# A change to a kernel

A Trainium2 kernel in Tile for eight cores. Each change is traced through the code before it is run; then its result is given, and at the end why.

## The inputs

From the reference program:

~~~python
kernel_name = 'mk_sandwich_d1_jaxref_r4_f5bb2b'
~~~

The reference program's inputs, by name, type and shape, before any split over the cores:

~~~text
L0_attn_x: bfloat16 [8, 512, 256]
L0_attn_Wqk_t: bfloat16 [256, 256]
L0_attn_Wv_t: bfloat16 [256, 256]
L0_attn_Wo_t: bfloat16 [256, 256]
L0_attn_tau_t: bfloat16 [16, 1, 1]
L0_attn_Wqk_c: bfloat16 [256, 256]
L0_attn_Wv_c: bfloat16 [256, 256]
L0_attn_Wo_c: bfloat16 [256, 256]
L0_attn_tau_c: bfloat16 [8, 1, 1]
L0_attn_ln1_w: bfloat16 [256]
L0_attn_ln1_b: bfloat16 [256]
L0_attn_ln2_w: bfloat16 [256]
L0_attn_ln2_b: bfloat16 [256]
L0_attn_gamma1: bfloat16 [256]
L0_attn_gamma2: bfloat16 [256]
L0_ffn_w_router: bfloat16 [256, 8]
L0_ffn_w1: bfloat16 [8, 256, 1024]
L0_ffn_b1: bfloat16 [8, 1024]
L0_ffn_w2: bfloat16 [8, 1024, 256]
L0_ffn_b2: bfloat16 [8, 256]
~~~

## The kernel

This version passes the check below. Parts that the changes do not touch are left out, as marked.

~~~python
import concourse.bass as bass
from concourse import mybir
from concourse.libnrt import TRN2_NUM_CORES_PER_NODE as NODE
from concourse.libnrt import PhysicalAddress, get_dma_mask_from_physical, logical_to_physical_core_id
BF = mybir.dt.bfloat16
F = mybir.dt.float32
U32 = mybir.dt.uint32
I16 = mybir.dt.int16
I32 = mybir.dt.int32
ET = mybir.EngineType
A = mybir.AluOpType
AF = mybir.ActivationFunctionType
X = mybir.AxisListType.X
EPS = 1e-5
NSB = 8
WHY = "counts of this core's 512 tokens, bounded by construction"
def phys(logical, node):
    return logical_to_physical_core_id(logical, node, trn_type="TRN2")
def mask(src, dst, node):
    return get_dma_mask_from_physical(phys(src, node), phys(dst, node))
def input_shard_spec():
    return {"L0_attn_x": (("core_a", "core_b", "hbm"), None, None)}
def kernel(tc, ins, outs):
    nc = tc.nc
    def behind(inst, prev):
        tc.add_manual_dep(inst.ins, prev.ins.name, mybir.DependencyInfo(mybir.DependencyClass.NoSync, mybir.DependencyReason.DATA))
    with tc.tile_pool(name="cp", bufs=1) as cp, tc.tile_pool(name="sp", bufs=2) as sp:
        ap_cm = tc.tile_pool(name="ap", bufs=2)
        wp = ap_cm.__enter__()
        pp_cm = tc.tile_pool(name="pp", bufs=1, space=bass.MemoryType.PSUM)
        pp = pp_cm.__enter__()
        n_ps = [0]
        def big(dt=F):
            n_ps[0] += 1
            return pp.tile([128, 1024 if dt == F else 2048], dt, name=f"big{n_ps[0]}", tag="big", bufs=2)
        def one(tag, dt=F):
            n_ps[0] += 1
            return pp.tile([128, 512 if dt == F else 1024], dt, name=f"{tag}{n_ps[0]}", tag=tag, bufs=3 if tag == "sb" else 1)
        def mt(tag, dt=F):
            n_ps[0] += 1
            return mp.tile([128, 512 if dt == F else 1024], dt, name=f"m{tag}{n_ps[0]}", tag=tag, bufs={"s": 3, "g": 1, "Y": 4}[tag])
        def sm(dt=F):
            return mt("s", dt)
        x = cp.tile([128, 4, 256], BF, name="x")
        xv = ins["L0_attn_x"][0].rearrange("(p t) d -> p t d", t=4)
        nc.sync.dma_start(out=x[:, 0:2, :], in_=xv[:, 0:2, :])
        nc.scalar.dma_start(out=x[:, 2:4, :], in_=xv[:, 2:4, :])
        rows1 = cp.tile([4, 128], BF, name="rows1")
        rows = cp.tile([84, 128], BF, name="rows")
        tau_b = cp.tile([128, 16], BF, name="tau_b")
        def loadw(name, dst):
            nc.sync.dma_start(out=dst, in_=ins[name].rearrange("(k p) e -> p k e", p=128))
        def loadrow(dst, name):
            nc.sync.dma_start(out=dst, in_=ins[name].rearrange("(k p) -> k p", p=128))
        wt = wp.tile([128, 2, 512], BF, name="wt", bufs=1)
        nc.sync.dma_start(out=tau_b[:], in_=ins["L0_attn_tau_t"].rearrange("h a b -> (a b h)").partition_broadcast(128))
        loadw("L0_attn_Wqk_t", wt[:, :, 0:256])
        loadrow(rows1[0:2, :], "L0_attn_ln1_w")
        loadrow(rows1[2:4, :], "L0_attn_ln1_b")
        loadw("L0_attn_Wv_t", wt[:, :, 256:512])
        wr = cp.tile([128, 2, 8], BF, name="wr")
        loadw("L0_ffn_w_router", wr[:])
        gam = wp.tile([128, 2, 256], BF, name="gam", bufs=1)
        nc.sync.dma_start(out=gam[:, 0, :], in_=ins["L0_attn_gamma1"][:].partition_broadcast(128))
        wo_t = wp.tile([128, 2, 264], BF, name="wo_t", bufs=1)
        loadw("L0_attn_Wo_t", wo_t[:, :, 0:256])
        nc.sync.dma_start(out=gam[:, 1, :], in_=ins["L0_attn_gamma2"][:].partition_broadcast(128))
        wo_c = wp.tile([128, 2, 264], BF, name="wo_c", bufs=1)
        loadw("L0_attn_Wo_c", wo_c[:, :, 0:256])
        tauc_b = cp.tile([128, 8], BF, name="tauc_b")
        nc.sync.dma_start(out=tauc_b[:], in_=ins["L0_attn_tau_c"].rearrange("h a b -> (a b h)").partition_broadcast(128))
# ... lines 72 to 75 left out
        wqk_c = wp.tile([128, 2, 256], BF, name="wqk_c", bufs=1)
        loadw("L0_attn_Wqk_c", wqk_c[:])
        wv_c = wp.tile([128, 2, 256], BF, name="wv_c", bufs=1)
        loadw("L0_attn_Wv_c", wv_c[:])
        w1 = cp.tile([128, 8, 2, 1024], BF, name="w1")
        w2 = cp.tile([128, 8, 8, 256], BF, name="w2")
# ... lines 82 to 84 left out
        ident = cp.tile([128, 128], BF, name="ident")
        epst = cp.tile([128, 1], F, name="epst")
        eps2 = cp.tile([128, 1], F, name="eps2")
        wrm = wp.tile([128, 512], BF, name="wrm", bufs=1)
        qA = wp.tile([128, 4, 16, 32], BF, name="qA", bufs=1)
        qB = wp.tile([128, 4, 16, 32], BF, name="qB", bufs=1)
        V = wp.tile([128, 4, 16, 17], BF, name="V", bufs=1)
        onesF = wp.tile([128, 128], F, name="onesF", bufs=1)
        cmask = wp.tile([128, 128], F, name="cmask", bufs=1)
        iota8 = cp.tile([128, 4, 8], F, name="iota8")
        utri = cp.tile([128, 128], BF, name="utri")
        onesB = cp.tile([128, 128], BF, name="onesB")
        iota1 = cp.tile([128, 512], I16, name="iota1")
        every = cp.tile([128, 8, 4, 256], BF, name="every")
        xg = cp.tile([128, 2, 2, 1024], BF, name="xg")
        yeb = [cp.tile([128, 2, 1024], BF, name=f"ye{i}") for i in range(2)]
        mv0 = cp.tile([128, 4, 2], F, name="mv0")
        r0 = cp.tile([128, 4, 1], F, name="r0")
        r1 = cp.tile([128, 4, 1], F, name="r1")
        nm1 = cp.tile([128, 4, 1], F, name="nm1")
        st16 = cp.tile([128, 16], F, name="st16")
        vec1 = cp.tile([128, 4], F, name="vec1")
        vec = cp.tile([128, 84], F, name="vec")
        xh = wp.tile([128, 4, 256], BF, name="xh", bufs=1)
        xT = wp.tile([128, 2, 512], BF, name="xT", bufs=1)
        lnT = wp.tile([128, 2, 512], BF, name="lnT", bufs=1)
        sq_ = wp.tile([128, 4, 16, 16], F, name="sq_", bufs=1)
        q2 = cp.tile([128, 4, 16], F, name="q2")
        rem = cp.tile([128, 4, 16], F, name="rem")
        aT, bT = {}, {}
        bm = [wp.tile([128, 4, 512], BF, name=f"bm{i}", bufs=1) for i in range(2)]
        Xc = cp.tile([128, 4, 8], F, name="Xc")
        XR = cp.tile([128, 4, 8], F, name="XR")
        csb = cp.tile([128, 8], F, name="csb")
        tauc = cp.tile([128, 2], F, name="tauc")
        att = wp.tile([128, 4, 256], BF, name="att", bufs=1)
        wT = wp.tile([128, 2, 2, 256], BF, name="wT", bufs=1)
        wrc = wp.tile([128, 2, 8], BF, name="wrc", bufs=1)
        nm0 = cp.tile([128, 4, 1], F, name="nm0")
        attT = wp.tile([128, 2, 512], BF, name="attT", bufs=1)
        Y = []
        def Yv(t, n=256):
            return Y[t][:, 0:n]
        def tsl(t):
            return slice(t * 128, t * 128 + 128)
        with tc.manual_schedule(engines={ET.PE, ET.DVE, ET.Activation, ET.Pool}):
            nc.scalar.preload_act_table_set("natural_log_exp_and_others")
            nc.vector.memset(wrm[:], 0.0)
            nc.gpsimd.memset(ident[:], 1.0)
            nc.gpsimd.affine_select(out=ident[:], in_=ident[:], compare_op=A.is_equal, fill=0.0, base=0,
                                    pattern=[[-1, 128]], channel_multiplier=1)
            nc.gpsimd.memset(epst[:], EPS)
            nc.gpsimd.memset(eps2[:], EPS * EPS)
            nc.vector.memset(qA[:, :, :, 16:32], 0.0)
            nc.vector.memset(qA[:, :, :, 19:22], -0.5)
            nc.vector.memset(V[:, :, :, 16:17], 1.0)
            nc.gpsimd.memset(qB[:, :, :, 16:32], 0.0)
            nc.gpsimd.memset(qB[:, :, :, 16:19], -0.5)
            xv_ = big(BF)
            xps, vps = xv_[:, 0:1024], xv_[:, 1024:2048]
            scr = big()
            def warm0(n, cols=512):
                for _ in range(n):
                    nc.tensor.matmul(scr[:, 0:cols], lhsT=wrm[:, 0:128], rhs=wrm[:, 0:cols], start=True, stop=True)
            def xTt(t):
                for k in range(2):
                    nc.tensor.transpose(xps[:, k * 512 + t * 128 : k * 512 + t * 128 + 128], x[:, t, k * 128 : k * 128 + 128], ident[:])
            warm0(5)
            sts = [sp.tile([128, 6], F, name="st", tag="st", bufs=4) for _ in range(4)]
            for t in range(5):
# ... lines 155 to 158 left out
                if t == 2:
                    nc.vector.tensor_scalar(out=st16[:], in0=tau_b[:], scalar1=-0.25, scalar2=1e-30, op0=A.mult, op1=A.max)
                if t == 3:
                    nc.vector.scalar_tensor_tensor(out=st16[:], in0=tau_b[:], scalar=0.25, in1=st16[:], op0=A.mult, op1=A.max)
            nc.scalar.activation(st16[:], st16[:], AF.Ln)
            nc.scalar.activation(st16[:], st16[:], AF.Exp, scale=0.5)
# ... lines 165 to 169 left out
            nc.scalar.activation(r1[:], r1[:], AF.Exp, scale=-0.5)
            nc.vector.scalar_tensor_tensor(out=nm1[:], in0=mv0[:, :, 0:1], scalar=-1.0, in1=r1[:], op0=A.mult, op1=A.mult)
            nc.tensor.transpose(vps[:, 0:4], rows1[:], ident[0:4, 0:4])
            warm0(2)
            for k in range(2):
                wv_ = wt[:, k, 0:256].rearrange("p (h d) -> p h d", d=16)
                nc.gpsimd.tensor_tensor(out=wv_, in0=wv_, in1=st16[:].unsqueeze(2).to_broadcast([128, 16, 16]), op=A.mult)
            for i, w in enumerate((wo_t, wo_c)):
                for k in range(2):
                    nc.gpsimd.tensor_tensor(out=w[:, k, 0:256], in0=w[:, k, 0:256], in1=gam[:, i, :], op=A.mult)
            for t in (0, 2, 3):
                nc.vector.tensor_scalar(out=xh[:, t, :], in0=x[:, t, :], scalar1=r1[:, t, :], scalar2=nm1[:, t, :],
                                        op0=A.mult, op1=A.add)
            nc.scalar.activation(xh[:, 1, :], x[:, 1, :], AF.Identity, scale=r1[:, 1, :], bias=nm1[:, 1, :])
            nc.vector.tensor_copy(out=vec1[:], in_=vps[:, 0:4])
            lq = [one("sb", BF), one("sb", BF), one("sb", BF), one("sa", BF)]
            lps = [[lq[0][:, 0:256], lq[1][:, 0:256]], [lq[2][:, 0:256], lq[3][:, 0:256]]]
            for h in range(2):
# ... lines 188 to 192 left out
                nc.vector.tensor_scalar(out=lnT[:, 0, hs], in0=lps[h][0], scalar1=vec1[:, 0:1], scalar2=vec1[:, 2:3],
                                        op0=A.mult, op1=A.add)
                nc.scalar.activation(lnT[:, 1, hs], lps[h][1], AF.Identity, scale=vec1[:, 1:2], bias=vec1[:, 3:4])
                warm0(1)
            for k in range(2):
                nc.scalar.copy(out=xT[:, k, :], in_=xps[:, k * 512 : k * 512 + 512])
            def proj(ps, w, n):
                for t in range(4):
                    for k in range(2):
                        nc.tensor.matmul(ps[:, t * n : t * n + n], lhsT=lnT[:, k, t * 128 : t * 128 + 128], rhs=w[:, k, :],
                                         start=k == 0, stop=k == 1)
            pjt = {}
            def pq(g):
                return pjt[g].rearrange("p (t h d) -> p t h d", t=4, d=16)
            def projq(g):
                proj(pjt[g], wt[:, :, 64 * g : 64 * g + 64], 64)
            def hsl(g):
                return slice(4 * g, 4 * g + 4)
            def qsum(g):
                nc.vector.reduce_sum(out=q2[:, :, hsl(g)], in_=sq_[:, :, hsl(g), :], axis=X)
            def qsplit(g, n=1):
                hs = slice(4 * g, 4 * g + 4 * n)
                def col(q, i):
                    return q[:, :, hs, i : i + 1].rearrange("p t h o -> p t (h o)")
                nc.vector.tensor_copy(out=col(qA, 16), in_=q2[:, :, hs])
                nc.vector.tensor_copy(out=col(qB, 19), in_=q2[:, :, hs])
                nc.vector.tensor_tensor(out=rem[:, :, hs], in0=q2[:, :, hs], in1=col(qA, 16), op=A.subtract)
                nc.vector.tensor_tensor(out=col(qA, 17), in0=q2[:, :, hs], in1=col(qA, 16), op=A.subtract)
                nc.vector.tensor_tensor(out=col(qB, 20), in0=q2[:, :, hs], in1=col(qA, 16), op=A.subtract)
                nc.vector.tensor_tensor(out=col(qA, 18), in0=rem[:, :, hs], in1=col(qA, 17), op=A.subtract)
                nc.vector.tensor_tensor(out=col(qB, 21), in0=rem[:, :, hs], in1=col(qA, 17), op=A.subtract)
            def abT(g, act):
                ps = [one("sb", BF), one("sb", BF)]
                for j, src in enumerate((qA, qB)):
                    for t in range(4):
                        nc.tensor.transpose(ps[j][:, t * 128 : t * 128 + 128],
                                            src[:, t, 4 * g : 4 * g + 4, :].rearrange("p h d -> p (h d)"), ident[:])
                aT[g] = wp.tile([128, 512], BF, name="aT", tag="aT")
                bT[g] = wp.tile([128, 512], BF, name="bT", tag="bT")
                nc.vector.tensor_copy(out=aT[g][:], in_=ps[0][:, 0:512])
                if act:
                    nc.scalar.copy(out=bT[g][:, 256:512], in_=ps[1][:, 256:512])
                    nc.vector.tensor_copy(out=bT[g][:, 0:256], in_=ps[1][:, 0:256])
                else:
                    nc.vector.tensor_copy(out=bT[g][:], in_=ps[1][:, 0:512])
                    for hh in range(4):
                        eng = nc.vector if g == 1 and hh < 2 else nc.gpsimd
                        eng.tensor_copy(out=bm[g % 2][32 * hh : 32 * hh + 32, hh, :], in_=bT[g][32 * hh : 32 * hh + 32, :])
            for g in range(2):
                pjt[g] = one("sb")[:, 0:256]
                projq(g)
            nc.scalar.copy(out=qA[:, :, hsl(0), 0:16], in_=pq(0))
            nc.scalar.activation(sq_[:, :, hsl(0), :], qA[:, :, hsl(0), 0:16], AF.Square)
            nc.vector.tensor_copy(out=qB[:, :, hsl(0), 0:16], in_=pq(0))
            pj = one("sa")
            for g in (2, 3):
                pjt[g] = pj[:, 256 * (g - 2) : 256 * (g - 2) + 256]
                projq(g)
            vp = big()
            proj(vp, wt[:, :, 256:512], 256)
            wps_ = one("sb", BF)
            for i, w in enumerate((wo_t, wo_c)):
                for k in range(2):
# ... lines 256 to 259 left out
            qsplit(0)
            wTf = wT[:].rearrange("p i j d -> p (i j d)")
            nc.vector.tensor_copy(out=qA[:, :, hsl(1), 0:16], in_=pq(1))
            for t in range(4):
                nc.scalar.copy(out=V[:, t, :, 0:16], in_=vp[:, t * 256 : t * 256 + 256].rearrange("p (h d) -> p h d", d=16))
            nc.scalar.activation(r0[:], mv0[:, :, 1:2], AF.Ln, bias=epst[:])
            nc.scalar.activation(r0[:], r0[:], AF.Exp, scale=-0.5)
            abT(0, True)
            nc.gpsimd.memset(onesB[:], 1.0)
            def sqp(g):
                nc.gpsimd.tensor_tensor(out=sq_[:, :, hsl(g), :], in0=qA[:, :, hsl(g), 0:16], in1=qA[:, :, hsl(g), 0:16], op=A.mult)
            sqp(1)
            nc.gpsimd.memset(bm[1][:], 0.0)
            NU = 24
            PS, E = {}, {}
            def S(u):
                pr_, n = divmod(u, 3)
                g = pr_ // 2
                w = 512 if g == 0 or n else 256
                PS[u] = ps = big() if w == 512 else one("sb")
                if 2 <= u < 6:
                    nc.tensor.matmul(ps[:, 0:512], lhsT=ident[:], rhs=wrm[:], start=True, stop=True)
                for i in range(2):
                    hh = 2 * (pr_ % 2) + i
                    p = slice(32 * hh, 32 * hh + 32)
                    for jb, o, c0 in (((2, 0, 256),), ((0, 0, 0),), ((3, 384, 384), (1, 0, 128)))[n]:
                        if g == 0:
                            a_, b_ = aT[0][p, tsl(jb)], bT[0][p, c0:512]
                        else:
                            a_, b_ = aT[g][:, tsl(jb)], bm[g % 2][:, hh, c0:512]
                        nc.tensor.matmul(ps[:, w * i + o : w * i + o + 512 - c0], lhsT=a_, rhs=b_, start=True, stop=True)
            def ex(u):
                w = 512 if u % 3 else 256
                ps = PS[u][:].rearrange("p (i n) -> p i n", i=2)
                E[u] = wp.tile([128, 2, w], BF, name="E", tag=f"E{w}", bufs=6 if u % 3 else 3)
                nc.scalar.activation(E[u][:], ps[:, :, 0:w], AF.Exp, scale=2.0)
            def up(pr_, i, jb, ib):
                n, o = ((1, 128 * ib), (2, 128 * ib - 128), (0, 128 * ib - 256), (2, 384))[jb]
                return E[3 * pr_ + n][:, i, o : o + 128]
            lowb = {}
            def T(u):
                pr_, n = divmod(u, 3)
                blocks = [(i, a, b) for i in range(2) for a, b in (((2, 3),), ((0, 1), (0, 2), (0, 3)), ((1, 2), (1, 3)))[n]]
                ps = one("sb", BF) if u < NU - 1 else sm(BF)
                w = len(blocks) * 128
                Lt = wp.tile([128, w], BF, name="Lt", tag=f"L{w}", bufs=3)
                for q, (i, a, b) in enumerate(blocks):
                    nc.tensor.transpose(ps[:, q * 128 : q * 128 + 128], up(pr_, i, a, b), ident[:])
                    lowb[pr_, i, b, a] = Lt[:, q * 128 : q * 128 + 128]
                nc.vector.tensor_copy(out=Lt[:], in_=ps[:, 0:w])
            avt = {}
            def AV(pr_, half):
                g, hp = divmod(pr_, 2)
                if pr_ == 7 and half == 0:
                    avt[g] = sm()
                elif hp == 0 and half == 0:
                    avt[g] = one("sa")
                avv = avt[g][:, 0:272].rearrange("p (t h d) -> p t h d", t=4, h=4)
                for ib in ((0, 2), (3, 1))[half]:
                    for i in range(2):
                        for jb in range(4):
                            e = up(pr_, i, jb, ib) if jb <= ib else lowb[pr_, i, jb, ib]
                            nc.tensor.matmul(avv[:, ib, 2 * hp + i, :], lhsT=e, rhs=V[:, jb, 2 * pr_ + i, :],
                                             start=jb == 0, stop=jb == 3)
                if half == 0:
                    return
                av = avv[:, :, 2 * hp : 2 * hp + 2, :]
                rc = wp.tile([128, 4, 2, 1], F, name="rc", tag="rc")
                nc.vector.reciprocal(out=rc[:], in_=av[:, :, :, 16:17])
                c0 = g * 64 + hp * 32
                nc.vector.tensor_tensor(out=att[:, :, c0 : c0 + 32].rearrange("p t (h d) -> p t h d", h=2),
                                        in0=av[:, :, :, 0:16], in1=rc[:].to_broadcast([128, 4, 2, 16]), op=A.mult)
            def attT_(k):
                ps = sm(BF) if k else one("sb", BF)
                for t in range(4):
                    nc.tensor.transpose(ps[:, tsl(t)], att[:, t, k * 128 : k * 128 + 128], ident[:])
                nc.vector.tensor_copy(out=attT[:, k, :], in_=ps[:, 0:512])
            def yinit(t):
                Y.append(mt("Y"))
                nc.scalar.activation(Yv(t), x[:, t, :], AF.Identity, scale=r0[:, t, :], bias=nm0[:, t, :])
            def yacc(k, last=False):
                for t in range(4):
                    nc.tensor.matmul(Yv(t, 264), lhsT=attT[:, k, tsl(t)], rhs=wo_t[:, k, :], start=False, stop=last, skip_group_check=True)
            def chain(g):
                nc.vector.tensor_copy(out=qB[:, :, hsl(g), 0:16], in_=qA[:, :, hsl(g), 0:16])
                qsum(g)
                qsplit(g)
            def qnat(g):
                nc.vector.tensor_copy(out=qA[:, :, hsl(g), 0:16], in_=pq(g))
                sqp(g)
                nc.gpsimd.tensor_copy(out=qB[:, :, hsl(g), 0:16], in_=qA[:, :, hsl(g), 0:16])
            def router():
                ps = one("sb")
                for t in range(4):
                    for k in range(2):
                        nc.tensor.matmul(ps[:, t * 8 : t * 8 + 8], lhsT=xT[:, k, t * 128 : t * 128 + 128], rhs=wr[:, k, :],
                                         start=k == 0, stop=k == 1)
                for k in range(2):
                    nc.tensor.matmul(ps[:, 32:40], lhsT=onesB[:], rhs=wr[:, k, :], start=k == 0, stop=k == 1)
                nc.vector.tensor_copy(out=Xc[:].rearrange("p t e -> p (t e)"), in_=ps[:, 0:32])
                nc.vector.tensor_copy(out=csb[:], in_=ps[:, 32:40])
                nc.gpsimd.tensor_tensor(out=nm0[:], in0=mv0[:, :, 0:1], in1=r0[:], op=A.mult)
                nc.gpsimd.tensor_scalar(out=nm0[:], in0=nm0[:], scalar1=-1.0, scalar2=None, op0=A.mult)
                for j in range(2):
                    nc.vector.scalar_tensor_tensor(out=wrc[:, j, :], in0=csb[:], scalar=-1.0 / 256, in1=wr[:, j, :], op0=A.mult, op1=A.add)
                for t in range(4):
                    nc.gpsimd.tensor_scalar(out=XR[:, t, :], in0=csb[:], scalar1=mv0[:, t, 0:1], scalar2=None, op0=A.mult)
                nc.gpsimd.tensor_tensor(out=Xc[:], in0=Xc[:], in1=XR[:], op=A.subtract)
                nc.gpsimd.tensor_tensor(out=XR[:], in0=Xc[:], in1=r0[:].to_broadcast([128, 4, 8]), op=A.mult)
            def wext():
                ps = one("sb")
                for i in range(2):
                    for k in range(2):
                        for j in range(2):
                            o = i * 16 + k * 8
                            nc.tensor.matmul(ps[:, o : o + 8], lhsT=wT[:, i, j, k * 128 : k * 128 + 128], rhs=wrc[:, j, :],
                                             start=j == 0, stop=j == 1)
                for i, w in enumerate((wo_t, wo_c)):
                    nc.vector.tensor_copy(out=w[:, :, 256:264], in_=ps[:, i * 16 : i * 16 + 16].rearrange("p (k e) -> p k e", e=8))
            def consts1():
                for hh in range(4):
                    nc.vector.tensor_scalar(out=tauc[32 * hh : 32 * hh + 32, :], in0=tauc_b[32 * hh : 32 * hh + 32, hh:8:4],
                                            scalar1=2.0 * 512.0 ** -0.5, scalar2=None, op0=A.mult)
                nc.gpsimd.memset(onesF[:], 1.0)
                nc.gpsimd.memset(cmask[:], -1e30)
                for hh in range(4):
                    nc.gpsimd.memset(cmask[32 * hh : 32 * hh + 32, 32 * hh : 32 * hh + 32], 0.0)
                for e in range(8):
                    nc.gpsimd.memset(iota8[:, :, e : e + 1], float(e))
                nc.gpsimd.memset(utri[:], 1.0)
                nc.gpsimd.affine_select(out=utri[:], in_=utri[:], compare_op=A.is_gt, fill=0.0, base=0,
                                        pattern=[[1, 128]], channel_multiplier=-1)
                nc.gpsimd.iota(iota1[:], pattern=[[1, 512]], base=0, channel_multiplier=0)
                for i in range(2):
                    nc.gpsimd.memset(yeb[i][:], 0.0)
                nc.gpsimd.memset(xg[:, :, :, 512:1024], 0.0)
            def vecs():
                ps = one("sb", BF)
                nc.tensor.transpose(ps[:, 0:84], rows[:], ident[0:84, 0:84])
                nc.vector.tensor_copy(out=vec[:], in_=ps[:, 0:84])
            side = {
                0: [router, lambda: qnat(2)],
                1: [lambda: abT(1, False)],
                2: [lambda: qnat(3)],
                3: [lambda: qsum(2)],
                4: [lambda: qsum(3)],
                5: [lambda: qsplit(2, 2), lambda: nc.gpsimd.memset(bm[0][:], 0.0)],
                6: [lambda: abT(2, False)],
                9: [wext],
                11: [lambda: abT(3, False), consts1],
                15: [vecs],
                17: [lambda: attT_(0)],
            }
            S(0)
            S(1)
            ex(0)
            nc.vector.tensor_copy(out=wTf, in_=wps_[:])
            chain(1)
            avq = []
            for u in range(NU):
                if u + 1 < NU:
                    ex(u + 1)
                for v in ([u + 2] if u + 2 < 6 else []) + ([u + 3] if 6 <= u + 3 < NU else []):
                    S(v)
                if u == NU - 1:
                    pp_cm.__exit__(None, None, None)
                    mp_cm = tc.tile_pool(name="mp", bufs=1, space=bass.MemoryType.PSUM, reuse_waits="tile")
                    mp = mp_cm.__enter__()
                    for t in range(4):
                        yinit(t)
                    Y_ = mt("g")
                T(u)
                if avq:
                    AV(*avq.pop(0))
                if u % 3 == 2:
                    avq += [(u // 3, 0), (u // 3, 1)]
                for f in side.get(u, ()):
                    f()
            for t in range(4):
                nc.vector.memset(Y[t][:, 256:264], 0.0)
            AV(*avq.pop(0))
            AV(*avq.pop(0))
            yacc(0)
            gbw = sm()
            def warm(n, cols=512):
                for _ in range(n):
                    nc.tensor.matmul(gbw[:, 0:cols], lhsT=ident[:], rhs=wt[:, 0, 0:cols], start=True, stop=True, skip_group_check=True)
            warm(2)
            attT_(1)
            warm(2)
        def lntiles(name):
            return (cp.tile([128, 4, 2], F, name="mv" + name), cp.tile([128, 4, 1], F, name="r" + name),
                    cp.tile([128, 4, 1], F, name="nm" + name))
        def bn(src, mv, t):
            st = sp.tile([128, 6], F, name="st", tag="st", bufs=4)
            nc.vector.bn_stats(out=st[:], in_=src)
            nc.vector.bn_aggr(out=mv[:, t, :], in_=st[:])
        def rs(h, r, var, scale=1.0):
            hs = slice(2 * h, 2 * h + 2)
            nc.scalar.activation(r[:, hs, :], var[:, hs, :], AF.Ln, bias=epst[:], scale=scale)
            nc.scalar.activation(r[:, hs, :], r[:, hs, :], AF.Exp, scale=-0.5)
        def neg(h, nmr, mean, r):
            hs = slice(2 * h, 2 * h + 2)
            nc.vector.scalar_tensor_tensor(out=nmr[:, hs, :], in0=mean[:, hs, :], scalar=-1.0, in1=r[:, hs, :], op0=A.mult, op1=A.mult)
        lcT = wp.tile([128, 2, 512], BF, name="lcT", bufs=1)
        qc = wp.tile([128, 4, 256], BF, name="qc", bufs=1)
        GI = wp.tile([128, 2, 128], F, name="GI", bufs=1)
        vT = wp.tile([128, 2, 512], BF, name="vT", bufs=1)
        L = wp.tile([128, 2, 128], F, name="L", bufs=1)
        nmx = cp.tile([128, 2], F, name="nmx")
        Pc = wp.tile([128, 2, 128], BF, name="Pc", bufs=1)
        den = cp.tile([128, 2], F, name="den")
        PW = wp.tile([128, 2, 264], BF, name="PW", bufs=1)
# ... lines 473 to 475 left out
        lgs = wp.tile([128, 4, 8], F, name="lgs", bufs=1)
        mc = wp.tile([128, 4, 8], F, name="mc", bufs=1)
        mx = cp.tile([128, 4, 8], F, name="mx")
        mi = cp.tile([128, 4, 8], U32, name="mi")
        x1 = cp.tile([128, 4, 256], F, name="x1")
        zh = cp.tile([128, 4, 256], BF, name="zh")
        ss = cp.tile([128, 4, 2, 2, 8], BF, name="ss")
        sf = cp.tile([128, 4, 2, 8], F, name="sf")
        mif = cp.tile([128, 4, 2], F, name="mif")
        nmc = cp.tile([128, 4, 1], F, name="nmc")
        v4 = cp.tile([128, 4, 1], F, name="v4")
        pr = cp.tile([128, 4, 8], F, name="pr")
        ps_ = cp.tile([128, 4, 1], F, name="ps_")
        gw = cp.tile([128, 4, 2], F, name="gw")
        cnti = cp.tile([1, 32], I32, name="cnti")
        cntf = cp.tile([1, 32], F, name="cntf")
        gg = cp.tile([128, 4, 2], F, name="gg")
        sq = ss[:].rearrange("p t a j e -> p t a (j e)")
        def regs(lo, engines, mn, mx_):
            return nc.values_load_multi_w_load_instructions(cnti[0:1, lo : lo + 8], engines=engines, min_val=mn, max_val=mx_,
                                                            skip_runtime_bounds_check_because=WHY)[1]
        shp = {}
        def shapes(key, eng, et):
            vals = regs(8, [et], 1, 512)
            shp[key] = [eng.shape_register(e) for e in range(8)]
            for e0 in range(0, 8, 4):
                eng.move_shape(shp[key][e0 : e0 + 4], [[(1, vals[e])] for e in range(e0, e0 + 4)])
        ALL = {ET.PE, ET.DVE, ET.Activation}
        with tc.manual_schedule(engines=ALL):
            yacc(1, True)
            warm(5)
            def stats(mv):
                sts = [sp.tile([128, 6], F, name="st", tag="st", bufs=4) for _ in range(4)]
                for t, ag in ((0, ()), (1, (0, 1)), (2, ()), (3, ())):
                    nc.vector.bn_stats(out=sts[t][:], in_=Yv(t))
                    for a in ag:
                        nc.vector.bn_aggr(out=mv[:, a, :], in_=sts[a][:])
                return lambda: [nc.vector.bn_aggr(out=mv[:, a, :], in_=sts[a][:]) for a in (2, 3)]
            aggr23 = stats(mv2)
            rs(0, r2, mv2[:, :, 1:2])
            neg(0, nm2, mv2[:, :, 0:1], r2)
            aggr23()
            tpp = [sm(BF), sm(BF)]
            def norm2(t):
                if t % 2 == 0:
                    nc.vector.tensor_scalar(out=xh[:, t, :], in0=Yv(t), scalar1=mv2[:, t, 0:1], scalar2=r2[:, t, :],
                                            op0=A.subtract, op1=A.mult)
                else:
                    nc.scalar.activation(xh[:, t, :], Yv(t), AF.Identity, scale=r2[:, t, :], bias=nm2[:, t, :])
                for k in range(2):
                    nc.tensor.transpose(tpp[k][:, tsl(t)], xh[:, t, k * 128 : k * 128 + 128], ident[:])
            def evac2(h):
                nc.vector.tensor_scalar(out=lcT[:, 0, h * 256 : h * 256 + 256], in0=tpp[0][:, h * 256 : h * 256 + 256], scalar1=vec[:, 64:65],
                                        scalar2=vec[:, 66:67], op0=A.mult, op1=A.add)
                nc.scalar.activation(lcT[:, 1, h * 256 : h * 256 + 256], tpp[1][:, h * 256 : h * 256 + 256], AF.Identity, scale=vec[:, 65:66],
                                     bias=vec[:, 67:68])
            def qk2(h):
                qps = sm()
                for i in range(2):
                    for k in range(2):
                        nc.tensor.matmul(qps[:, i * 256 : i * 256 + 256], lhsT=lcT[:, k, tsl(2 * h + i)], rhs=wqk_c[:, k, :],
                                         start=k == 0, stop=k == 1)
                (nc.scalar.copy if h else nc.vector.tensor_copy)(out=qc[:, 2 * h : 2 * h + 2, :].rearrange("p t d -> p (t d)"), in_=qps[:])
            norm2(0)
            norm2(1)
            warm(1)
            rs(1, r2, mv2[:, :, 1:2])
            neg(1, nm2, mv2[:, :, 0:1], r2)
            evac2(0)
            norm2(2)
            norm2(3)
            warm(1)
            evac2(1)
            qk2(0)
            qk2(1)
            gps = Y_[:, 0:256]
            for t in range(4):
                for m in range(2):
                    nc.tensor.matmul(gps[:, tsl(m)], lhsT=qc[:, t, tsl(m)], rhs=qc[:, t, tsl(m)], start=t == 0 and m == 0, stop=t == 3,
                                     skip_group_check=True)
            nc.vector.scalar_tensor_tensor(out=GI[:], in0=gps.rearrange("p (m c) -> p m c", m=2), scalar=-0.5,
                                           in1=ident[:].unsqueeze(1).to_broadcast([128, 2, 128]), op0=A.mult, op1=A.mult)
            vps = [sm(), sm()]
            for m in range(2):
                for k in range(2):
                    nc.tensor.matmul(vps[m][:], lhsT=wv_c[:, k, tsl(m)], rhs=lcT[:, k, :], start=k == 0, stop=k == 1)
                if m == 0:
                    nc.scalar.copy(out=vT[:, m, :], in_=vps[m][:])
                    nc.tensor.matmul(gps, lhsT=onesF[:], rhs=GI[:].rearrange("p m c -> p (m c)"), start=False, stop=True,
                                     skip_group_check=True)
            warm(6)
            for m in range(2):
                nc.vector.scalar_tensor_tensor(out=L[:, m, :], in0=gps[:, tsl(m)], scalar=tauc[:, m : m + 1], in1=cmask[:],
                                               op0=A.mult, op1=A.add)
            for m in range(2):
                nc.vector.tensor_reduce(out=nmx[:, m : m + 1], in_=L[:, m, :], axis=X, op=A.max, negate=True)
                nc.scalar.activation(Pc[:, m, :], L[:, m, :], AF.Exp, bias=nmx[:, m : m + 1], accum_out=den[:, m : m + 1])
            nc.scalar.copy(out=vT[:, 1, :], in_=vps[1][:])
            for m in range(2):
                nc.vector.reciprocal(out=den[:, m : m + 1], in_=den[:, m : m + 1])
                nc.vector.tensor_scalar(out=Pc[:, m, :], in0=Pc[:, m, :], scalar1=den[:, m : m + 1], scalar2=None, op0=A.mult)
                ps = sm()
                nc.tensor.matmul(ps[:, 0:264], lhsT=Pc[:, m, :], rhs=wo_c[:, m, :], start=True, stop=True)
                if m == 0:
                    nc.scalar.copy(out=PW[:, m, :], in_=ps[:, 0:264])
                else:
                    nc.vector.tensor_copy(out=PW[:, m, :], in_=ps[:, 0:264])
            warm(1)
            for m in range(2):
                for t in range(4):
                    nc.tensor.matmul(Yv(t, 264), lhsT=vT[:, m, tsl(t)], rhs=PW[:, m, :], start=False, stop=m == 1, skip_group_check=True)
            warm(13)
            sqd = wp.tile([128, 256], F, name="sqd", bufs=1)
            def x1u(t):
                nc.vector.scalar_tensor_tensor(out=x1[:, t, :], in0=Yv(t), scalar=r3[:, t, :], in1=x[:, t, :], op0=A.mult, op1=A.add)
            def sq4(t):
                nc.scalar.activation(sqd[:], x1[:, t, :], AF.Square, bias=nmc[:, t, :], accum_out=v4[:, t, :])
            def zh_(t):
                nc.scalar.activation(zh[:, t, :], x1[:, t, :], AF.Identity, scale=r4[:, t, :], bias=nm4[:, t, :])
            yr = sq_[:].rearrange("p t h d -> p t (h d)")
            def x1v(t):
                nc.scalar.activation(yr[:, t, :], Yv(t), AF.Identity, scale=r3[:, t, :])
                nc.gpsimd.tensor_tensor(out=x1[:, t, :], in0=yr[:, t, :], in1=x[:, t, :], op=A.add)
            def lg(t):
                nc.vector.scalar_tensor_tensor(out=lgs[:, t, :], in0=mc[:, t, :], scalar=r3[:, t, :], in1=Xc[:, t, :], op0=A.mult, op1=A.add)
            aggr23 = stats(mv3)
            for t in range(4):
                nc.vector.tensor_tensor(out=mc[:, t, :], in0=Y[t][:, 256:264], in1=XR[:, t, :], op=A.add)
            rs(0, r3, mv3[:, :, 1:2])
            aggr23()
# ... lines 606 to 631 left out
            nc.scalar.activation(r4[:], r4[:], AF.Exp, scale=-0.5)
            pos = sm()
            pv = pos[:, 0:64].rearrange("p (t a) -> p t a", t=4)
            nc.tensor.matmul(pv, lhsT=utri[:], rhs=sq[:, :, 0, :], start=True, stop=False, skip_group_check=True)
            for i in range(1, 4):
                nc.tensor.matmul(pv[:, i:4, :], lhsT=onesB[:], rhs=sq[:, 0 : 4 - i, 0, :], start=False, stop=False, skip_group_check=True)
            for i in range(4):
                nc.tensor.matmul(pv, lhsT=onesB[:], rhs=sq[:, i, 1, :].unsqueeze(1).to_broadcast([128, 4, 16]), start=False, stop=i == 3,
                                 skip_group_check=True)
            pos2 = sm()
# ... lines 642 to 646 left out
            P = cp.tile([128, 2, 4, 512], BF, name="P", bufs=1)
            def P_(j, t):
                nc.vector.tensor_scalar(out=P[:, j, t, :], in0=iota1[:], scalar1=gg[:, t, j : j + 1], scalar2=None, op0=A.is_equal)
# ... lines 650 to 675 left out
            gh = cp.tile([128, 4, 2, 2], BF, name="gh")
# ... lines 677 to 679 left out
        ap_cm = tc.tile_pool(name="fw", bufs=2, reuse_waits="tile")
        wp = ap_cm.__enter__()
        pp_cm = tc.tile_pool(name="fp", bufs=1, space=bass.MemoryType.PSUM, reuse_waits="tile")
        fp = pp_cm.__enter__()
        def ft(tag, bufs, dt=F):
            n_ps[0] += 1
            return fp.tile([128, 512 if dt == F else 1024], dt, name=f"f{n_ps[0]}", tag=tag, bufs=bufs)
        with tc.manual_schedule(engines=ALL):
            xes = {}
            def takeA(e):
                xes[e] = wp.tile([128, 2, 1024], BF, name="xe", tag="xe", bufs=3)
                nc.vector.tensor_copy(out=xes[e][:, :, 0:512], in_=xg[:, :, 0, bass.ds(sA[e], 512)])
            def takeB(e):
                nc.vector.tensor_copy(out=xes[e][:, :, bass.ds(cA[e], 512)], in_=xg[:, :, 1, bass.ds(sB[e], 512)])
            def take(e):
                takeA(e)
                takeB(e)
# ... lines 697 to 709 left out
            def ptt(q, b):
                for i in range(4):
                    sb = 2 * q + b
                    nc.tensor.transpose(ptp[q][:, b * 512 + i * 128 : b * 512 + i * 128 + 128],
                                        P[:, sb // 4, i, sb % 4 * 128 : sb % 4 * 128 + 128], ident[:])
# ... lines 715 to 719 left out
        PT = wp.tile([128, NSB, 512], BF, name="PTs", bufs=1)
        yS = wp.tile([128, 2, 2, 1024], BF, name="yS", bufs=1)
        hTs, ypss = {}, {}
        def ffn1(e, m):
            if m == 0:
                hTs[e] = wp.tile([128, 8, 512], BF, name="hT", tag="hT", bufs=2)
            pe, ac = shp["pe"][e], shp["act"][e]
            ps = ft("h", 4)
            for k in range(2):
                nc.tensor.matmul(ps[:].shape_from_register(pe), lhsT=w1[:, e, k, m * 128 : m * 128 + 128],
                                 rhs=xes[e][:, k, 0:512].shape_from_register(pe), start=k == 0, stop=k == 1)
            return nc.scalar.activation(hTs[e][:, m, :].shape_from_register(ac), ps[:].shape_from_register(ac), AF.Gelu_apprx_tanh,
                                        bias=vec[:, e * 8 + m : e * 8 + m + 1])
        def ffn2(e, k, ms):
            if 0 in ms:
                ypss[e, k] = ft("y", 2)
            yps, pe, dv = ypss[e, k], shp["pe"][e], shp["dve"][e]
            for m in ms:
                nc.tensor.matmul(yps[:].shape_from_register(pe), lhsT=w2[:, e, m, k * 128 : k * 128 + 128],
                                 rhs=hTs[e][:, m, :].shape_from_register(pe), start=m == 0, stop=m == 7)
            if 7 in ms:
                nc.vector.tensor_scalar(out=yeb[e % 2][:, k, 0:512].shape_from_register(dv), in0=yps[:].shape_from_register(dv),
                                        scalar1=vec[:, 68 + e * 2 + k : 69 + e * 2 + k], scalar2=None, op0=A.add)
        def give(e, k0, k1):
            nc.vector.tensor_copy(out=yS[:, k0:k1, 0, bass.ds(sA[e], 512)], in_=yeb[e % 2][:, k0:k1, 0:512])
            nc.vector.tensor_copy(out=yS[:, k0:k1, 1, bass.ds(sB[e], 512)], in_=yeb[e % 2][:, k0:k1, bass.ds(cA[e], 512)])
        def pt(q):
            nc.vector.tensor_copy(out=PT[:, 2 * q : 2 * q + 2, :].rearrange("p s n -> p (s n)"), in_=ptp[q][:])
        wsl = wp.tile([128, NSB], F, name="wsl", bufs=1)
        ysb = wp.tile([128, NSB, 256], BF, name="ysb", bufs=1)
        mv5, r5, nm5 = lntiles("5")
        mine = wp.tile([128, 4, 256], BF, name="mine", bufs=1)
        f5 = wp.tile([128, 4, 256], F, name="f5", bufs=1)
        with tc.manual_schedule(engines=ALL):
# ... lines 754 to 807 left out
            def bn5(t):
                sts[t] = sp.tile([128, 6], F, name="st", tag="st", bufs=4)
                nc.vector.bn_stats(out=sts[t][:], in_=opss[t][:, 0:256])
            def ag5(t):
                nc.vector.bn_aggr(out=mv5[:, t, :], in_=sts[t][:])
                behind(nc.scalar.activation(r5[:, t, :], mv5[:, t, 1:2], AF.Ln, bias=epst[:]), lnexp)
                nc.scalar.activation(r5[:, t, :], r5[:, t, :], AF.Exp, scale=-0.5)
            def st5(t):
                bn5(t)
                ag5(t)
            def sub5(t):
                nc.vector.tensor_scalar(out=f5[:, t, :], in0=opss[t][:, 0:256], scalar1=mv5[:, t, 0:1], scalar2=None, op0=A.subtract)
            def out5(t):
                nc.vector.scalar_tensor_tensor(out=mine[:, t, :], in0=f5[:, t, :], scalar=r5[:, t, :], in1=x1[:, t, :], op0=A.mult, op1=A.add)
# ... lines 822 to 851 left out
~~~

## The check

Each version is built for the chip and then run in the instruction-level simulator with its race detector on. The run must end, and the outputs must be finite and agree with the reference within bounds. A version can fail by a data race, a semaphore race, a deadlock, NaN or inf, wrong values, a read of memory that it has not written, or a refusal by the build. The simulator fills memory that was never written with NaN and refuses most reads of bytes that still belong to an earlier tile. Tile gives a tile its slot at its first write; tiles of one tag take their slots in the order in which the code first writes them, while other ready work may be reordered; a deadlock over slots is found when the kernel is built.

## Change 1, to the kernel above

~~~diff
--- before.py
+++ after.py
@@ -38,7 +38,7 @@
             return pp.tile([128, 512 if dt == F else 1024], dt, name=f"{tag}{n_ps[0]}", tag=tag, bufs=3 if tag == "sb" else 1)
         def mt(tag, dt=F):
             n_ps[0] += 1
-            return mp.tile([128, 512 if dt == F else 1024], dt, name=f"m{tag}{n_ps[0]}", tag=tag, bufs={"s": 3, "g": 1, "Y": 4}[tag])
+            return mp.tile([128, 512 if dt == F else 1024], dt, name=f"m{tag}{n_ps[0]}", tag=tag, bufs=4)
         def sm(dt=F):
             return mt("s", dt)
         x = cp.tile([128, 4, 256], BF, name="x")
@@ -58,8 +58,8 @@
         loadrow(rows1[0:2, :], "L0_attn_ln1_w")
         loadrow(rows1[2:4, :], "L0_attn_ln1_b")
         loadw("L0_attn_Wv_t", wt[:, :, 256:512])
-        wr = cp.tile([128, 2, 8], BF, name="wr")
-        loadw("L0_ffn_w_router", wr[:])
+        wr = cp.tile([128, 2, 9], BF, name="wr")
+        loadw("L0_ffn_w_router", wr[:, :, 0:8])
         gam = wp.tile([128, 2, 256], BF, name="gam", bufs=1)
         nc.sync.dma_start(out=gam[:, 0, :], in_=ins["L0_attn_gamma1"][:].partition_broadcast(128))
         wo_t = wp.tile([128, 2, 264], BF, name="wo_t", bufs=1)
@@ -119,7 +119,6 @@
         tauc = cp.tile([128, 2], F, name="tauc")
         att = wp.tile([128, 4, 256], BF, name="att", bufs=1)
         wT = wp.tile([128, 2, 2, 256], BF, name="wT", bufs=1)
-        wrc = wp.tile([128, 2, 8], BF, name="wrc", bufs=1)
         nm0 = cp.tile([128, 4, 1], F, name="nm0")
         attT = wp.tile([128, 2, 512], BF, name="attT", bufs=1)
         Y = []
@@ -133,6 +132,7 @@
             nc.gpsimd.memset(ident[:], 1.0)
             nc.gpsimd.affine_select(out=ident[:], in_=ident[:], compare_op=A.is_equal, fill=0.0, base=0,
                                     pattern=[[-1, 128]], channel_multiplier=1)
+            nc.gpsimd.memset(wr[:, :, 8:9], -1.0 / 256)
             nc.gpsimd.memset(epst[:], EPS)
             nc.gpsimd.memset(eps2[:], EPS * EPS)
             nc.vector.memset(qA[:, :, :, 16:32], 0.0)
@@ -277,7 +277,7 @@
                 g = pr_ // 2
                 w = 512 if g == 0 or n else 256
                 PS[u] = ps = big() if w == 512 else one("sb")
-                if 2 <= u < 6:
+                if u in (2, 3, 5):
                     nc.tensor.matmul(ps[:, 0:512], lhsT=ident[:], rhs=wrm[:], start=True, stop=True)
                 for i in range(2):
                     hh = 2 * (pr_ % 2) + i
@@ -311,10 +311,10 @@
             def AV(pr_, half):
                 g, hp = divmod(pr_, 2)
                 if pr_ == 7 and half == 0:
-                    avt[g] = sm()
+                    avt[g, 1] = sm()
                 elif hp == 0 and half == 0:
-                    avt[g] = one("sa")
-                avv = avt[g][:, 0:272].rearrange("p (t h d) -> p t h d", t=4, h=4)
+                    avt[g, 0] = avt[g, 1] = one("sa")
+                avv = avt[g, hp][:, 0:272].rearrange("p (t h d) -> p t h d", t=4, h=4)
                 for ib in ((0, 2), (3, 1))[half]:
                     for i in range(2):
                         for jb in range(4):
@@ -352,16 +352,14 @@
                 ps = one("sb")
                 for t in range(4):
                     for k in range(2):
-                        nc.tensor.matmul(ps[:, t * 8 : t * 8 + 8], lhsT=xT[:, k, t * 128 : t * 128 + 128], rhs=wr[:, k, :],
+                        nc.tensor.matmul(ps[:, t * 8 : t * 8 + 8], lhsT=xT[:, k, t * 128 : t * 128 + 128], rhs=wr[:, k, 0:8],
                                          start=k == 0, stop=k == 1)
                 for k in range(2):
-                    nc.tensor.matmul(ps[:, 32:40], lhsT=onesB[:], rhs=wr[:, k, :], start=k == 0, stop=k == 1)
+                    nc.tensor.matmul(ps[:, 32:40], lhsT=onesB[:], rhs=wr[:, k, 0:8], start=k == 0, stop=k == 1)
                 nc.vector.tensor_copy(out=Xc[:].rearrange("p t e -> p (t e)"), in_=ps[:, 0:32])
                 nc.vector.tensor_copy(out=csb[:], in_=ps[:, 32:40])
                 nc.gpsimd.tensor_tensor(out=nm0[:], in0=mv0[:, :, 0:1], in1=r0[:], op=A.mult)
                 nc.gpsimd.tensor_scalar(out=nm0[:], in0=nm0[:], scalar1=-1.0, scalar2=None, op0=A.mult)
-                for j in range(2):
-                    nc.vector.scalar_tensor_tensor(out=wrc[:, j, :], in0=csb[:], scalar=-1.0 / 256, in1=wr[:, j, :], op0=A.mult, op1=A.add)
                 for t in range(4):
                     nc.gpsimd.tensor_scalar(out=XR[:, t, :], in0=csb[:], scalar1=mv0[:, t, 0:1], scalar2=None, op0=A.mult)
                 nc.gpsimd.tensor_tensor(out=Xc[:], in0=Xc[:], in1=XR[:], op=A.subtract)
@@ -371,11 +369,14 @@
                 for i in range(2):
                     for k in range(2):
                         for j in range(2):
-                            o = i * 16 + k * 8
-                            nc.tensor.matmul(ps[:, o : o + 8], lhsT=wT[:, i, j, k * 128 : k * 128 + 128], rhs=wrc[:, j, :],
+                            o = i * 18 + k * 9
+                            nc.tensor.matmul(ps[:, o : o + 9], lhsT=wT[:, i, j, k * 128 : k * 128 + 128], rhs=wr[:, j, :],
                                              start=j == 0, stop=j == 1)
                 for i, w in enumerate((wo_t, wo_c)):
-                    nc.vector.tensor_copy(out=w[:, :, 256:264], in_=ps[:, i * 16 : i * 16 + 16].rearrange("p (k e) -> p k e", e=8))
+                    for k in range(2):
+                        o = i * 18 + k * 9
+                        nc.vector.scalar_tensor_tensor(out=w[:, k, 256:264], in0=csb[:], scalar=ps[:, o + 8 : o + 9], in1=ps[:, o : o + 8],
+                                                       op0=A.mult, op1=A.add)
             def consts1():
                 for hh in range(4):
                     nc.vector.tensor_scalar(out=tauc[32 * hh : 32 * hh + 32, :], in0=tauc_b[32 * hh : 32 * hh + 32, hh:8:4],
@@ -399,12 +400,12 @@
                 nc.vector.tensor_copy(out=vec[:], in_=ps[:, 0:84])
             side = {
                 0: [router, lambda: qnat(2)],
-                1: [lambda: abT(1, False)],
-                2: [lambda: qnat(3)],
+                1: [lambda: qnat(3)],
+                2: [lambda: abT(1, False)],
                 3: [lambda: qsum(2)],
                 4: [lambda: qsum(3)],
                 5: [lambda: qsplit(2, 2), lambda: nc.gpsimd.memset(bm[0][:], 0.0)],
-                6: [lambda: abT(2, False)],
+                7: [lambda: abT(2, False)],
                 9: [wext],
                 11: [lambda: abT(3, False), consts1],
                 15: [vecs],
@@ -419,7 +420,7 @@
             for u in range(NU):
                 if u + 1 < NU:
                     ex(u + 1)
-                for v in ([u + 2] if u + 2 < 6 else []) + ([u + 3] if 6 <= u + 3 < NU else []):
+                for v in ([u + 2] if u + 2 < 7 else []) + ([u + 3] if 7 <= u + 3 < NU else []):
                     S(v)
                 if u == NU - 1:
                     pp_cm.__exit__(None, None, None)
@@ -427,7 +428,6 @@
                     mp = mp_cm.__enter__()
                     for t in range(4):
                         yinit(t)
-                    Y_ = mt("g")
                 T(u)
                 if avq:
                     AV(*avq.pop(0))
@@ -444,7 +444,7 @@
             def warm(n, cols=512):
                 for _ in range(n):
                     nc.tensor.matmul(gbw[:, 0:cols], lhsT=ident[:], rhs=wt[:, 0, 0:cols], start=True, stop=True, skip_group_check=True)
-            warm(2)
+            warm(1)
             attT_(1)
             warm(2)
         def lntiles(name):
@@ -544,11 +544,11 @@
             evac2(0)
             norm2(2)
             norm2(3)
-            warm(1)
             evac2(1)
             qk2(0)
+            warm(1)
             qk2(1)
-            gps = Y_[:, 0:256]
+            gps = sm()[:, 0:256]
             for t in range(4):
                 for m in range(2):
                     nc.tensor.matmul(gps[:, tsl(m)], lhsT=qc[:, t, tsl(m)], rhs=qc[:, t, tsl(m)], start=t == 0 and m == 0, stop=t == 3,
~~~

### Trace

1. The hunks in diff order.
- `mt`: every tag in PSUM pool `mp` gets `bufs=4`; tags are "s", "Y" and, before, "g".
- `wr` becomes [128,2,9]; the load fills columns 0:8, and a Pool memset puts -1/256 in column 8.
- `wrc` is removed, along with its two writes in `router`.
- `S`: the dummy matmul runs for u in (2,3,5), not for 4.
- `AV`: `avt` is keyed by (g, hp).
- `router`: reads `wr[:, k, 0:8]`.
- `wext`: nine columns per block at stride 9, combined by four `scalar_tensor_tensor`.
- `side`: `abT(1)` moves 1 to 2, `qnat(3)` 2 to 1, `abT(2)` 6 to 7.
- The S loop bound goes from 6 to 7.
- `Y_` is removed; `gps` becomes an "s" tile.
- Two warm-up edits.

2. PSUM space. An F tile is 512*4 = 2048 bytes, and a BF tile is 1024*2 = 2048. Before: 3+1+4 = 8 banks. After: "s" 4 + "Y" 4 = 8 banks, with `mt("g")` gone. It fits exactly.

3. Do the seeds in `Y` still meet set written-bits? `yinit` seeds by ScalarE and `yacc` uses `start=False`. The Trainium skill on PSUM says such a matmul adds only where an earlier matmul left the bit set, and that a start clears the whole bank. `Y` is the first tag used in `mp` before and after. `pp` first uses "big", 2 slots of 2 banks, so four Y banks over those four is the natural layout. The last big tiles are S(22) and S(23). S(22) has n=1: 512 columns per bank, all set. S(23) has n=2: it writes 384:512, then 0:384 with `start=True`, leaving 0:384 set. `Yv(t, 264)` needs 0:264. The diff changes neither unit, nor the count of big tiles, nor the place of "Y", so the accumulation stands.

4. Does dropping the dummy at u=4 leave a column unwritten? u=4 gives pr_=1, n=1, block (0,0,0): 512 columns for each i, at 0 and 512. `ex(4)` reads 0:512 of each i. All are written by `start=True` matmuls. Row tiles 64 and 96 write separate banks, i=0 and i=1. The dummy supplied nothing that is read.

5. S coverage. Before the loop S(0), S(1). u=0: S(2). u=3: S(5) only, because 6 is not >= 7. u=4: S(6), then S(7). u=5: S(8). u=20: S(23). Each unit is emitted once. `ex(6)` is emitted at u=5, after S(6). S(7) needs PS[4]'s big slot, released by `ex(4)` at u=3; S(8) needs PS[5]'s, released by `ex(5)` at u=4. No unit reads a score tile before it exists.

6. Side moves. S(6) first needs `aT[1]` and `bm[1]`, at u=4; `abT(1)` runs at u=2 and the memset of `bm[1]` precedes the loop. `abT(2)` at u=7 needs `qsplit(2,2)` and the memset of `bm[0]`, both u=5; S(12) reads them at u=9. The two `aT` slots: `aT[2]` takes `aT[0]`'s, last read by S(5) at u=3. `qnat(3)` reads the "sa" tile `pj` at u=1, before AV(0,0) wants "sa" at u=3.

7. Can three "sb" slots lock at u=7? S(9), issued at u=6, holds one until `ex(9)` at u=8. T(7) takes a second; `abT(2)` takes the third and then T(7)'s, whose DVE copy is already emitted ahead of `abT`'s copies. At u=4, S(6) takes a slot after `abT(1)` and T(3), whose copies are emitted. Every release comes from an earlier instruction, so no cycle forms.

8. `AV` keys. `avq` gains (0,0),(0,1) at u=2, popped at u=3 and 4. For pr_=0, both `avt[0,0]` and `avt[0,1]` are the "sa" tile; pr_=1 uses `avt[0,1]`. For pr_=6 the tile is `avt[3,0]`. For pr_=7 half 0, `avt[3,1]` becomes the "s" tile and half 1 reads the same. No key is missing.

9. `wr` bytes. The DMA writes columns 0:8 and Pool writes column 8: disjoint bytes, both traced under `wr`. A bf16 start at byte 16 or 34 is element aligned. -1/256 is exact in bf16. `router` reads 0:8; `wext` at u=9 reads all nine, after both writers by tracked dependency. The column is neither NaN nor unordered.

10. `wext` arithmetic. Offsets are 0, 9, 18, 27; the last ends at 36 of 512. Before: sum of wT*(wr - csb/256). Now: ps[0:8] + csb * sum(wT * -1/256). `csb` comes from `onesB` as lhsT, so each partition holds the same column sums, and the factor may leave the contraction. The results agree, with less bf16 rounding. Is the instruction legal? The Trainium skill on PSUM allows VectorE one tensor input from PSUM and does not count pointer scalars: `in1` is PSUM, `csb` is SBUF, the scalar is [128,1] fp32, and the bf16 output is in SBUF. Shapes are all [128,8]. `csb` was written at u=0.

11. The "s" slots with `gps` in them. `gbw` holds one through the warm-ups. At `qk2`, `tpp` has two and `qps` takes the fourth; the next `qps` takes a slot freed by `evac2(1)`. `gps` takes another freed slot, and `vps` uses the remaining two once the `qc` copies finish. That is 4-2 = 2, as before with 3-1 = 2. PW's `ps` waits on the `vT` copies or the reads of `gps` for `L`, all emitted. Later tiles have at least as much room, even if a left-out line still read `gps`.

12. Does another tile clear `gps` bits between its two uses? The first matmul, t=0 m=0, starts and sets 0:128. The m=1 block overwrites its clear columns and then adds. The `onesF` matmul adds on 0:256. The tile stays live until `L` reads it, so `vps` and `gbw` are in other banks. The sum survives.

13. Warm-ups. `warm(1)` still writes `gbw` first, and the moved `warm(1)` between `qk2` calls only rewrites `gbw`. Their data is not used in the printed lines.

14. Weighing. No printed use of `wrc` or `Y_` remains; left-out lines were marked untouched. The riskiest access is `gps` in the shared "s" tag, closed by the fourth slot and by one tile holding the bank until `L`. Next is the `Y` seed, closed by S(23) ending on 0:384. The forecast is a pass.

Verdict before the run: it passes the check (chance of passing: 87 in 100).

### Result

The version passed the check.

## Why change 1 passed

A near version deadlocked:

~~~text
concourse.bass_interp.DeadlockException: Deadlock detected!
Core 0, ins I-1062, BassTilePoolBoundary (release boundary of pool pp) from kernel.py::431 deadlocked waiting for instruction I-1083, InstTensorTensor from kernel.py::335 to complete in instruction I-1062
Core 0, ins I-1062, BassTilePoolBoundary (release boundary of pool pp) from kernel.py::431 deadlocked waiting for instruction I-1082, InstReciprocal from kernel.py::333 to complete in instruction I-1062
Core 0, ins I-1062, BassTilePoolBoundary (release boundary of pool pp) from kernel.py::431 deadlocked waiting for instruction I-3683, BassTileRelease from test.py::544 to start in instruction I-1062
[cut]
~~~

From that version to this one:

~~~diff
--- before.py
+++ after.py
@@ -324,9 +324,4 @@
                 if half == 0:
                     return
-                if pr_ != 6:
-                    norm_av(pr_)
-            def norm_av(pr_):
-                g, hp = divmod(pr_, 2)
-                avv = avt[g, hp][:, 0:272].rearrange("p (t h d) -> p t h d", t=4, h=4)
                 av = avv[:, :, 2 * hp : 2 * hp + 2, :]
                 rc = wp.tile([128, 4, 2, 1], F, name="rc", tag="rc")
@@ -441,5 +436,4 @@
                 for f in side.get(u, ()):
                     f()
-            norm_av(6)
             for t in range(4):
                 nc.vector.memset(Y[t][:, 256:264], 0.0)
~~~

The easiest place to break is the normalisation for `pr_` 6. Its scores-times-V tile is `avt[3, 0]`, an "sa" tile of pool `pp`, while `pr_` 7 takes `avt[3, 1]` from `sm()` in `mp`. The loop appends (6, 0) and (6, 1) to `avq` at u=20 and pops them at u=21 and 22. `AV(6, 1)` then runs `nc.vector.reciprocal` and `nc.vector.tensor_tensor` at once, so both reads of the `pp` tile are emitted before `pp_cm.__exit__` at u=23.

The near version skipped them with `if pr_ != 6:` and called `norm_av(6)` after the loop, behind the exit. Its message has the release boundary of `pp`, I-1062, waiting for InstReciprocal I-1082, InstTensorTensor I-1083 and a BassTileRelease. The first two are that call: counted from the hunk header, its `nc.vector.reciprocal` and `nc.vector.tensor_tensor` stand on lines 333 and 335 of the near version, and after the exit only `norm_av(6)` runs them on a tile of `pp`, since `pr_` 7 reads an `mp` tile. The message is cut, so the other arm of the cycle is likely that these instructions stood behind the boundary.

The rule, from the message and code: a pool's release boundary waits for every access to its tiles, so on an engine that `manual_schedule` orders each must be emitted ahead of work that waits for that boundary. The earlier kernel was protected by the same in-place normalisation. The rest holds too: `mp` fills eight banks, and `wext` reads one PSUM tensor plus a pointer scalar, as the Trainium skill on PSUM allows.

On a chip. No chip run of this version is shown, and a pass in the simulator leaves that open.

The trace in hindsight. The forecast was right. Steps 2, 10, 11 and 12 decided it: 4+4 banks, offsets 0, 9, 18 and 27 ending at 36, and one `gps` tile held until `L`.

Step 8 recounted the `avt` keys correctly but did not place the `pr_` 6 reads at u=22, before the `pp` exit at u=23, which is the point the near version broke. Step 3 rested on a guess, "the natural layout"; the pass shows the seeded sums came out right in the simulator. Step 11 allowed for a left-out reader of `gps`, and the pass settles that the slots suffice.

To carry over. When work on a PSUM tile is deferred past a loop that closes the tile's pool, place its last read against the pool's exit by counting the queue of pending calls.
